# A change to a kernel

A Trainium2 kernel in raw Bass. Each change is traced through the code before it is run; then its result is given, and at the end why.

## The inputs

From the reference program:

~~~python
kernel_name = 'mk_conv_preact_d2_conv_nchw64_r2_a839ab'
~~~

The reference program's inputs, by name, type and shape:

~~~text
x: float32 [32, 32, 56, 56]
L0_conv_weight: float32 [32, 3136, 288]
L0_conv_bias: float32 [32, 3136]
L1_conv_W_emb: float32 [32, 32]
L1_conv_b_emb: float32 [32]
L1_conv_W_att: float32 [64, 1]
L1_conv_b_att: float32 [1]
L1_conv_W_conv: float32 [64, 32]
L1_conv_b_conv: float32 [32]
L1_conv_gamma: float32 [32]
L1_conv_beta: float32 [32]
~~~

## The kernel

This version passes the check below. Parts that the changes do not touch are left out, as marked.

~~~python
from contextlib import ExitStack
import concourse.bass as bass
from concourse import mybir
FP32 = mybir.dt.float32
U32 = mybir.dt.uint32
BF16 = mybir.dt.bfloat16
ALU = mybir.AluOpType
ACT = mybir.ActivationFunctionType
AX = mybir.AxisListType
BATCH, C, H, W = 32, 32, 56, 56
N = H * W
K = 3
IN_DIM = C * K * K
NEIGHBOURS = 16
P = 128
# ... lines 16 to 19 left out
SLOPE = 0.1
# ... lines 21 to 23 left out
QN = N // PER
# ... lines 25 to 28 left out
def gate(engine, sem, value, passed):
    engine.wait_ge(sem, value)
    engine.sem_inc(passed, 1)
def normalise_input(nc, x, xg):
    x_rows = x.rearrange("b c h w -> (b c) (h w)")
    with ExitStack() as stack:
        enter = stack.enter_context
# ... lines 36 to 39 left out
        std = enter(nc.sbuf_tensor("std", [P, 2], FP32))
        scale = enter(nc.sbuf_tensor("scale", [P, 2], FP32))
        shift = enter(nc.sbuf_tensor("shift", [P, 2], FP32))
        eps = enter(nc.sbuf_tensor("eps", [P, 1], FP32))
# ... lines 44 to 67 left out
        def _(dve):
# ... lines 69 to 71 left out
            with dve.Fori(0, GROUPS // 2) as i:
                for par in range(2):
# ... lines 74 to 80 left out
                    nc.vector.reciprocal(scale[:, par:par + 1], std[:, par:par + 1]).then_inc(chain, 1)
                    dve.wait_ge(chain, NCH + 1)
                    nc.vector.scalar_tensor_tensor(shift[:, par:par + 1], moments[:, par, 0:1], -1.0, scale[:, par:par + 1],
                                                   ALU.mult, ALU.mult).then_inc(coef_ready, 1)
                    dve.sem_clear(chain)
        @block.scalar
        def _(act):
            act.sem_inc(normed, x_free_credit)
            act.wait_ge(cleared, 3)
            with act.Fori(0, GROUPS // 2) as i:
                for par in range(2):
                    g = i * 2 + par
                    act.wait_ge(moments_ready, g + 1)
                    nc.scalar.activation(std[:, par:par + 1], moments[:, par, 1:2], ACT.Sqrt, bias=eps[:, 0:1]).then_inc(std_ready, 1)
                    act.wait_ge(coef_ready, g + 1)
                    act.wait_ge(stored[par], 16 * PER * (i + 1))
                    nc.scalar.activation(padded[:, par, :, 1:1 + W], x_in[:, par, :].rearrange("p (h w) -> p h w", w=W),
                                         ACT.Identity, bias=shift[:, par:par + 1], scale=scale[:, par:par + 1]).then_inc(normed, 1)
# ... lines 99 to 115 left out
def convolve(nc, weight, xg, conv):
    SLOTS = 4
# ... lines 118 to 120 left out
    with ExitStack() as stack:
        enter = stack.enter_context
# ... lines 123 to 126 left out
        ident = enter(nc.sbuf_tensor("ident_c", [P, P], FP32))
# ... lines 128 to 139 left out
        passed = enter(nc.semaphore("c_passed"))
# ... lines 141 to 154 left out
        def _(sp):
            def body(row, before, j, r, u):
# ... lines 157 to 163 left out
                for q in range(PER):
                    at = (row * W + j * (2 * SLOTS) + (u * SLOTS + q * QN)) * IN_DIM
                    sp.dma_start(w_in[C * q:C * (q + 1), u, :, :].rearrange("o s i -> o (s i)"),
                                 weight_rows[:, bass.ds(at, SLOTS * IN_DIM)]).then_inc(w_loaded[u], 16)
# ... lines 168 to 174 left out
        def _(pool):
            nc.gpsimd.memset(ident[:], 0.0).then_inc(ident_ready, 1)
            pool.wait_ge(ident_ready, 1)
            nc.gpsimd.affine_select(out=ident[:], in_=ident[:], compare_op=ALU.not_equal, fill=1.0, base=0,
                                    pattern=[[-1, P]], channel_multiplier=1).then_inc(ident_ready, 1)
        @block.tensor
        def _(pe):
# ... lines 182 to 184 left out
            def turn(before, s, u):
                pe.wait_ge(wt_ready, before + (s + 1))
                for k in range(K):
                    last = nc.tensor.transpose(w_ps[0:KC, s, k * P:(k + 1) * P], w_in[:, u, s, k::K], ident[:])
                last.then_inc(turned, 1)
            def body(row, before, j, r, u):
                if u is None:
                    gate(pe, win_loaded[r], (row - r) * (8 * K) + 16 * K, passed)
# ... lines 193 to 208 left out
        def _(act):
            act.sem_inc(wt_ready, WT_FREE)
            def body(row, before, j, r, u):
                if u is None:
                    return
                for s in range(SLOTS):
                    act.wait_ge(turned, before + (s + 1 + TURN_FREE))
                    act.wait_ge(multiplied, before + (s - SLOTS + 1 + MUL_FREE))
                    nc.scalar.activation(w_turned[:, s, :], w_ps[0:KC, s, 0:K * P], ACT.Copy).then_inc(wt_ready, 1)
# ... lines 218 to 232 left out
def prepare(nc, x, conv, bias, W_emb, W_att, feat, unit, base, half_sq, share, table):
    conv_rows, base_rows = conv.rearrange("b c n -> (b c) n"), base.rearrange("b c n -> (b c) n")
    x_rows = x.rearrange("b c h w -> (b c) (h w)")
    TBANK = 3
    TBANKS = -(-TSTEP // TBANK)
    TRING = 4
    TW = PER * ROWLEN
    STORES = 3 + 3 * PER
    with ExitStack() as stack:
        enter = stack.enter_context
# ... lines 243 to 252 left out
        eps = enter(nc.sbuf_tensor("eps_p", [P, 1], FP32))
# ... lines 254 to 273 left out
        feat_ready = enter(nc.semaphore("p_feat"))
        norm_ready = enter(nc.semaphore("p_norm"))
        rnorm_ready = enter(nc.semaphore("p_rnorm"))
        unit_ready = enter(nc.semaphore("p_unit"))
        squares_ready = enter(nc.semaphore("p_squares"))
# ... lines 279 to 285 left out
        mean, var, std, scale, shift, sumsq, norm, rnorm = range(8)
# ... lines 287 to 289 left out
        def _(sp):
            for par in range(2):
                sp.sem_inc(stored[par], 16 * STORES)
            for b in range(PER):
                sp.dma_start(bias_sb[C * b:C * (b + 1), :], bias[:, :]).then_inc(const_loaded, 16)
# ... lines 295 to 320 left out
        def _(dve):
# ... lines 322 to 330 left out
            for b in range(PER):
                nc.vector.tensor_scalar(to_table[C * b:C * (b + 1), b, C:C + 1], half_ps[C * b:C * (b + 1), 0, 1:2],
                                        1.0 - SLOPE, None, ALU.mult).then_inc(chain, 1)
                nc.vector.tensor_scalar(shares[C * b:C * (b + 1), PER + b:PER + b + 1], half_ps[C * b:C * (b + 1), 0, 0:1],
                                        SLOPE, None, ALU.mult).then_inc(chain, 1)
# ... lines 336 to 339 left out
            with dve.Fori(0, GROUPS // 2) as i:
                for par in range(2):
# ... lines 342 to 344 left out
                    nc.vector.tensor_tensor(x1_g, x1_g, x_sb[:, par, :], ALU.add).then_inc(chain, 1)
                    dve.wait_ge(chain, 1)
                    nc.vector.tensor_tensor(x1_g, x1_g, bias_sb[:, :], ALU.add).then_inc(chain, 1)
# ... lines 348 to 353 left out
                    nc.vector.reciprocal(col(par, scale), col(par, std)).then_inc(chain, 1)
                    dve.wait_ge(chain, 3 + NCH)
                    nc.vector.scalar_tensor_tensor(col(par, shift), col(par, mean), -1.0, col(par, scale),
                                                   ALU.mult, ALU.mult).then_inc(coef_ready, 1)
                    dve.wait_ge(feat_ready, g + 1)
                    nc.vector.tensor_tensor(x_sb[:, par, :], x1_g, feat_sb[:, par, :], ALU.add).then_inc(base_ready, 1)
                    dve.wait_ge(norm_ready, g + 1)
                    nc.vector.tensor_scalar(col(par, rnorm), col(par, norm), 1e-12, 1.0 / UNIT_SCALE,
                                            ALU.max, ALU.mult).then_inc(chain, 1)
                    dve.wait_ge(chain, 4 + NCH)
                    nc.vector.reciprocal(col(par, rnorm), col(par, rnorm)).then_inc(rnorm_ready, 1)
# ... lines 365 to 373 left out
        def _(act):
            act.wait_ge(const_ready, 1)
            with act.Fori(0, GROUPS // 2) as i:
                for par in range(2):
                    g = i * 2 + par
                    act.wait_ge(moments_ready, g + 1)
                    nc.scalar.activation(col(par, std), col(par, var), ACT.Sqrt, bias=eps[:, 0:1]).then_inc(std_ready, 1)
                    act.wait_ge(coef_ready, g + 1)
                    nc.scalar.activation(feat_sb[:, par, :], x1_sb[:, par, :], ACT.Identity, bias=col(par, shift),
                                         scale=col(par, scale)).then_inc(feat_ready, 1)
# ... lines 384 to 390 left out
                    nc.scalar.activation(unit_sb[:, par, :], feat_sb[:, par, :], ACT.Copy,
                                         scale=col(par, rnorm)).then_inc(unit_ready, 1)
                    nc.scalar.activation(squares[:, :], feat_sb[:, par, :], ACT.Square,
                                         scale=col(par, rnorm)).then_inc(squares_ready, 1)
# ... lines 395 to 398 left out
                    for c0, n in ((0, 4), (4, 3)):
                        act.wait_ge(half_made, g * NCH + (c0 + n + 1))
                        nc.scalar.activation(half_sb[:, c0 * CH:(c0 + n) * CH].rearrange("p (a b) -> p a b", b=CH),
                                             half_ps[0:2 * PER, 0:n, 0:CH], ACT.Copy).then_inc(half_ready, 1)
                    act.sem_clear(chain_act)
        @block.tensor
        def _(pe):
# ... lines 406 to 409 left out
            with pe.Fori(0, GROUPS // 2) as i:
                for par in range(2):
                    g = i * 2 + par
                    pe.wait_ge(feat_ready, g + 1)
                    for t in range(TBANKS):
# ... lines 415 to 418 left out
                        for k in range(t * TBANK, min((t + 1) * TBANK, TSTEP)):
                            at = (k - t * TBANK) * TW
                            last = nc.tensor.matmul(table_ps[0:TCOLS, t % TRING, at:at + TW],
# ... lines 422 to 447 left out
        enter = stack.enter_context
# ... lines 449 to 474 left out
TILES = -(-N // P)
# ... lines 476 to 478 left out
RING = 5
Y_TILES = 4
Y_GROUPS = -(-TILES // Y_TILES)
SUM_LAG = 4
NORM_LAG = 5
Y_LAG = 6
COPY_LAG = 7
STORE_LAG = 8
class Tile:
    def __init__(self, i, at):
        self.i, self.at = i, at
        here = at % PAIR
        self.par, self.ring, self.half, self.c = here % 2, here % RING, here // TILES, here % TILES
        self.group = self.c // Y_TILES
        self.group_par = (self.half * Y_GROUPS + self.group) % 2
    def count(self, rate=1, extra=0):
        return self.i * (PAIR * rate) + (self.at * rate + extra)
    def same_par(self, rate, extra=0):
        return self.i * (TILES * rate) + (self.at // 2 * rate + extra)
    def batch(self, rate=1, extra=0):
        return self.i * (2 * rate) + (self.at // TILES * rate + extra)
    def pair(self, rate, extra=0):
        return self.i * rate + (self.at // PAIR * rate + extra)
    def groups(self, extra=0):
        return self.i * (2 * Y_GROUPS) + (self.at // TILES * Y_GROUPS + self.group + extra)
    def same_group_par(self, rate, extra=0):
        return self.i * (Y_GROUPS * rate) + ((self.at // TILES * Y_GROUPS + self.group) // 2 * rate + extra)
# ... lines 506 to 508 left out
    def group_at(self):
        first = self.group * Y_TILES * P
        return first, min(Y_TILES * P, N - first)
    def begins_group(self):
        return self.c % Y_TILES == 0
    def ends_group(self):
        return self.c % Y_TILES == Y_TILES - 1 or self.c == TILES - 1
# ... lines 516 to 520 left out
    with engine.Fori(0, BATCH // 2 - 1) as i:
        for k in range(PAIR):
            body(lambda lag: Tile(i, STORE_LAG + k - lag))
    for s in range(STORE_LAG + ALL - PAIR, ALL + STORE_LAG):
        fixed(s)
def attend(nc, feat, unit, pieces, share, table, W_emb, b_emb, W_att, b_att, W_conv, b_conv, y):
    BANK = 512
    SCH = 392
    QUAD = PER * SCH
    KD = C + 1
    PIECES = 3
    KP = C * (PER - 1) + PIECES
    H8 = NEIGHBOURS // 2
    PART = 224
    PARTS = N // PART
    EARLY = PARTS // 2
    POOL_COLS = N // 2
    GROUP = 4
    T_GROUPS = -(-TILES // GROUP)
    T_BANK, SUM_BANK, Y_BANK = 4 * BANK, 6 * BANK, 7 * BANK
    FLAG = Y_BANK + BANK - 1
    Y0 = 32
    NEVER = -3.0e38
    MARGIN = 1.0e12
    TINY = 2.0 ** -22
    OWN = TILES
    STEEP = 1.0 - SLOPE
    LOADS = 2 * PER + 4
    SCORED, SUMMED = 2 * PER, PER
    with ExitStack() as stack:
        enter = stack.enter_context
        points = enter(nc.sbuf_tensor("points", [P, 2, N], FP32))
        halves = enter(nc.sbuf_tensor("halves_a", [KP, 2, N], BF16))
        minus = enter(nc.sbuf_tensor("minus", [KP, P], BF16))
        shares = enter(nc.sbuf_tensor("shares_a", [P, 2, N], FP32))
        rows = enter(nc.sbuf_tensor("rows", [P, 2, TILES + 1, ROWLEN], FP32))
        own = enter(nc.sbuf_tensor("own", [P, 2, TILES + 1], FP32))
# ... lines 558 to 564 stand in the diff
        rest = enter(nc.sbuf_tensor("rest", [P, PARTS * H8], FP32))
        weight8 = enter(nc.sbuf_tensor("weight8", [P, PARTS, H8], FP32))
        best = enter(nc.sbuf_tensor("best", [P, NEIGHBOURS], FP32))
        bound = enter(nc.sbuf_tensor("bound", [P, 2], FP32))
        bound_low = enter(nc.sbuf_tensor("bound_low", [P, 2], FP32))
        over = enter(nc.sbuf_tensor("over", [P, 2], FP32))
        under = enter(nc.sbuf_tensor("under", [P, 2], FP32))
        margin = enter(nc.sbuf_tensor("margin", [P, 2], FP32))
# ... lines 573 to 580 stand in the diff
        ident = enter(nc.sbuf_tensor("ident_a", [P, P], FP32))
        emb_bias = enter(nc.sbuf_tensor("emb_bias", [C + 1, 1], FP32))
        spread = enter(nc.sbuf_tensor("spread", [C + 1, P], FP32))
        att_own = enter(nc.sbuf_tensor("att_own", [C + 1, 1], FP32))
        att_other = enter(nc.sbuf_tensor("att_other", [C + 1, 1], FP32))
        att_bias = enter(nc.sbuf_tensor("att_bias", [P, 1], FP32))
        y_own = enter(nc.sbuf_tensor("y_own", [KD, C], FP32))
        y_agg = enter(nc.sbuf_tensor("y_agg", [P, C], FP32))
        ps = enter(nc.psum_tensor("psum", [P, 8 * BANK], FP32))
        cleared = enter(nc.semaphore("a_cleared"))
        const_loaded = enter(nc.semaphore("a_const"))
        spread_ready = enter(nc.semaphore("a_spread"))
        bias_made = enter(nc.semaphore("a_bias"))
        bias_ready = enter(nc.semaphore("a_bias_ready"))
        ident_ready = enter(nc.semaphore("a_ident"))
        batch0 = enter(nc.semaphore("a_batch0"))
        batch1 = enter(nc.semaphore("a_batch1"))
        scored = enter(nc.semaphore("a_scored"))
        scores_in = enter(nc.semaphore("a_scores_in"))
        own_ready = enter(nc.semaphore("a_own"))
        rises_ready = enter(nc.semaphore("a_rises"))
        logits_ready = enter(nc.semaphore("a_logits"))
        doubt_ready = enter(nc.semaphore("a_doubt"))
# ... lines 604 to 613 stand in the diff
        summed = enter(nc.semaphore("a_summed"))
        agg_ready = enter(nc.semaphore("a_agg"))
        feat0 = enter(nc.semaphore("a_feat0"))
        feat1 = enter(nc.semaphore("a_feat1"))
        y_made = enter(nc.semaphore("a_y_made"))
        y_in = enter(nc.semaphore("a_y_in"))
        y_stored0 = enter(nc.semaphore("a_y_stored0"))
        y_stored1 = enter(nc.semaphore("a_y_stored1"))
        sp_passed = enter(nc.semaphore("a_sp_passed"))
        pe_passed = enter(nc.semaphore("a_pe_passed"))
        dve_passed = enter(nc.semaphore("a_dve_passed"))
        chain = enter(nc.semaphore("a_chain"))
        exact = enter(nc.semaphore("a_exact"))
        block = enter(nc.Block())
        batch_in, feat_in, y_stored = [batch0, batch1], [feat0, feat1], [y_stored0, y_stored1]
        SCORED_FREE, SUMMED_FREE, MASKED_FREE, Y_FREE, FEAT_FREE = 1, 1, 1, 1, 2
        def turned_bank(t, g):
            return T_BANK + (t.par * T_GROUPS + g) % 2 * BANK
        @block.sync
        def _(sp):
            for par in range(2):
                sp.sem_inc(y_stored[par], 16)
            sp.wait_ge(cleared, 6)
            with nc.allow_non_contiguous_dma(reason="a few small weights"):
                sp.dma_start(emb_bias[0:C, :], b_emb.rearrange("(k o) -> k o", o=1)).then_inc(const_loaded, 16)
                sp.dma_start(att_own[0:C, :], W_att[0:C, :]).then_inc(const_loaded, 16)
                sp.dma_start(att_own[C:C + 1, :], b_att.rearrange("(k o) -> k o", o=1)).then_inc(const_loaded, 16)
                sp.dma_start(att_other[0:C, :], W_att[C:2 * C, :]).then_inc(const_loaded, 16)
                sp.dma_start(y_own[0:C, :], W_conv[0:C, :]).then_inc(const_loaded, 16)
                sp.dma_start(y_own[C:C + 1, :], b_conv.rearrange("(o k) -> o k", o=1)).then_inc(const_loaded, 16)
                for b in range(PER):
                    sp.dma_start(y_agg[C * b:C * (b + 1), :], W_conv[C:2 * C, :]).then_inc(const_loaded, 16)
            def load_batch(b, half):
                cols = bass.ds(b * N, N)
                for r in range(PER):
                    sp.dma_start(points[C * r:C * (r + 1), half, :], unit[:, cols]).then_inc(batch_in[half], 16)
                    sp.dma_start(halves[C * r:C * r + PIECES, half, :], pieces[:, cols]).then_inc(batch_in[half], 16)
# ... lines 651 to 656 left out
                    sp.dma_start(rows[:, half, OWN, :], table[bass.ds(b * N + (N - P), P), :]).then_inc(batch_in[half], 16)
            def next_batch(t):
                gate(sp, scored, t.batch(SCORED * TILES, SCORED_FREE), sp_passed)
                gate(sp, masked_ready, t.batch(TILES, MASKED_FREE), sp_passed)
                gate(sp, summed, t.batch(SUMMED * TILES, SUMMED_FREE), sp_passed)
                load_batch(t.batch(1, 1), 1 - t.half)
            def load_features(t):
                gate(sp, y_made, t.groups(FEAT_FREE - 1), sp_passed)
                first, width = t.group_at()
                sp.dma_start(own_feat[0:C, t.group_par, 0:width],
                             feat[:, bass.ds(t.batch(N, first), width)]).then_inc(feat_in[t.group_par], 16)
            def store_y(t):
                gate(sp, y_in, t.groups(Y_FREE + 1), sp_passed)
                first, width = t.group_at()
                sp.dma_start(y[bass.ds(t.batch(), 1), :, first:first + width].rearrange("o c n -> (o c) n"),
                             y_sb[Y0:Y0 + C, t.group_par, 0:width]).then_inc(y_stored[t.group_par], 16)
            def body(tile):
                here = tile(0)
                if here and here.c == 7 and not (isinstance(here.i, int) and here.at > ALL - TILES):
                    next_batch(here)
                if tile(SUM_LAG) and tile(SUM_LAG).begins_group():
                    load_features(tile(SUM_LAG))
                if tile(STORE_LAG) and tile(STORE_LAG).ends_group():
                    store_y(tile(STORE_LAG))
            load_batch(0, 0)
            each_step(sp, body)
            for par in range(2):
                sp.wait_ge(y_stored[par], 16 + 16 * (BATCH * Y_GROUPS // 2))
        @block.gpsimd
        def _(pool):
            pool.wait_ge(cleared, 6)
            nc.gpsimd.affine_select(out=ident[:], in_=ident[:], compare_op=ALU.not_equal, fill=1.0, base=0,
                                    pattern=[[-1, P]], channel_multiplier=1).then_inc(ident_ready, 1)
            def add_slope(t, passed):
                pool.wait_ge(rises_ready, t.count(1, 1))
                if passed is not None:
# ... lines 693 to 698 stand in the diff
                if tile(0):
                    add_slope(tile(0), tile(1))
            each_step(pool, body)
        @block.tensor
        def _(pe):
            pe.sem_inc(scored, SCORED_FREE)
            pe.sem_inc(summed, SUMMED_FREE)
            pe.sem_inc(y_made, FEAT_FREE)
            pe.wait_ge(const_loaded, 16 * (6 + PER))
            pe.wait_ge(spread_ready, 1)
            nc.tensor.matmul(ps[:, 0:1], spread[:], att_own[:], start=True, stop=False)
            nc.tensor.matmul(ps[:, 0:1], spread[:], att_other[:], start=False, stop=True).then_inc(bias_made, 1)
            pe.wait_ge(bias_ready, 1)
            pe.wait_ge(ident_ready, 1)
            def score(t, quad):
                if quad == 0 and t.c == 0:
                    gate(pe, batch_in[t.half], t.pair(16 * LOADS, 16 * LOADS), pe_passed)
                if not (isinstance(t.i, int) and t.at == 0 and quad == 0):
                    gate(pe, scores_in, t.count(2, quad), pe_passed)
                for r in range(PER):
                    at = (quad * PER + r) * SCH
                    nc.tensor.matmul(ps[:, r * BANK:r * BANK + SCH], points[C * r:C * (r + 1), t.half, t.queries()],
                                     points[C * r:C * (r + 1), t.half, at:at + SCH], start=True, stop=False)
                for r in range(PER):
                    at = (quad * PER + r) * SCH
                    nc.tensor.matmul(ps[:, r * BANK:r * BANK + SCH], minus[C * r:C * r + PIECES, :],
                                     halves[C * r:C * r + PIECES, t.half, at:at + SCH], start=False, stop=True).then_inc(scored, 1)
            def add_doubts(t):
                gate(pe, doubt_ready, t.count(1, 1), pe_passed)
                if not (isinstance(t.i, int) and t.at == 0):
                    gate(pe, doubts_in, t.count(), pe_passed)
                nc.tensor.matmul(ps[0:1, FLAG:FLAG + 1], above[:], ones[:], start=True, stop=True).then_inc(doubts_made, 1)
            def turn(t, g):
                if g == 0:
                    gate(pe, exp_ready, t.count(1, 1), pe_passed)
                if g >= 2 or not (isinstance(t.i, int) and t.at == 0):
                    gate(pe, turned_in, t.count(T_GROUPS, g - 1), pe_passed)
                bank = turned_bank(t, g)
                for u in range(min(GROUP, TILES - g * GROUP)):
                    j = g * GROUP + u
                    width = min(P, N - j * P)
# ... lines 740 to 754 stand in the diff
                                            turned_sb[0:width, t.par, j, :], start=j < PER, stop=j + PER >= TILES)
                    if j + PER >= TILES:
                        last.then_inc(summed, 1)
            def convolve_1x1(t):
                gate(pe, agg_ready, t.count(1, 1), pe_passed)
                gate(pe, feat_in[t.group_par], t.same_group_par(16, 16), pe_passed)
                gate(pe, y_in, t.groups(Y_FREE), pe_passed)
                width = t.group_at()[1]
                first = Y_TILES * P - width if t.c < TILES - 1 else P - width
                out = ps[Y0:Y0 + C, Y_BANK:Y_BANK + width]
                nc.tensor.matmul(out, y_agg[:], agg[:, t.group_par, first:first + width], start=True, stop=False)
                nc.tensor.matmul(out, y_own[:], own_feat[:, t.group_par, 0:width], start=False, stop=True).then_inc(y_made, 1)
            def body(tile):
                here, coming, past, older = tile(0), tile(-1), tile(3), tile(SUM_LAG)
                if older:
                    turn(older, 5)
                if coming:
                    score(coming, 0)
                if older:
                    turn(older, 6)
                if past:
                    turn(past, 0)
                if here:
                    add_doubts(here)
                if past:
                    turn(past, 1)
                if coming:
                    score(coming, 1)
                if past:
                    turn(past, 2)
                    turn(past, 3)
                if tile(Y_LAG) and tile(Y_LAG).ends_group():
                    convolve_1x1(tile(Y_LAG))
# ... lines 788 to 794 stand in the diff
        def _(act):
            act.wait_ge(bias_made, 1)
            nc.scalar.activation(att_bias[:], ps[:, 0:1], ACT.Copy, scale=STEEP).then_inc(bias_ready, 1)
            def begin_batch(t):
                act.wait_ge(bias_ready, 1)
                act.wait_ge(batch_in[t.half], t.pair(16 * LOADS, 16 * LOADS))
                nc.scalar.activation(own[:, t.half, 0:TILES - 1], rows[:, t.half, 0:TILES - 1, C], ACT.Identity,
                                     bias=att_bias[:, 0:1]).then_inc(own_ready, 1)
                nc.scalar.activation(own[:, t.half, TILES:TILES + 1], rows[:, t.half, TILES:TILES + 1, C], ACT.Identity,
                                     bias=att_bias[:, 0:1]).then_inc(own_ready, 1)
                act.wait_ge(own_ready, t.batch(2, 2))
            def rise(t, used):
                if used is not None:
                    act.wait_ge(turned, used.count(T_GROUPS, T_GROUPS))
                at = t.c if t.c < TILES - 1 else OWN
                nc.scalar.activation(masked[:, t.ring, :], shares[:, t.half, :], ACT.Relu, bias=own[:, t.half, at:at + 1],
                                     scale=STEEP / SLOPE).then_inc(rises_ready, 1)
            def copy_scores(t, quad, used):
                act.wait_ge(scored, t.count(SCORED, SCORED_FREE + PER * (quad + 1)))
                if used is not None:
                    act.wait_ge(masked_ready, used.count(1, MASKED_FREE + 1))
# ... lines 816 to 830 stand in the diff
                    act.wait_ge(summed, used.count(SUMMED, SUMMED_FREE + SUMMED))
                bank, width = turned_bank(t, g), min(BANK, TILES * P - g * BANK)
                high = P if g < T_GROUPS - 1 else LAST
                nc.scalar.activation(turned_sb[0:high, t.par, g * GROUP:g * GROUP + width // P, :].rearrange("p a b -> p (a b)"),
                                     ps[0:high, bank:bank + width], ACT.Copy).then_inc(turned_in, 1)
            def body(tile):
                coming, past, older = tile(-1), tile(3), tile(SUM_LAG)
                if older:
                    copy_turned(older, 6)
                if coming:
                    copy_scores(coming, 0, tile(1))
                if past:
                    copy_turned(past, 0, tile(5))
                    copy_turned(past, 1)
                if coming:
                    if coming.c == 0:
                        begin_batch(coming)
                    rise(coming, tile(RING - 1))
                if past:
                    copy_turned(past, 2)
                if coming:
                    copy_scores(coming, 1, None)
# ... lines 853 to 859 stand in the diff
                    copy_turned(past, 4)
                    copy_turned(past, 5)
            each_step(act, body)
        @block.vector
        def _(dve):
            dve.sem_inc(y_in, Y_FREE)
            dve.sem_inc(masked_ready, MASKED_FREE)
            for t, value in ((ident, 0.0), (emb_bias, 1.0), (att_own, 0.0), (att_other, 0.0)):
                nc.vector.memset(t[:], value).then_inc(cleared, 1)
            nc.vector.memset(spread[:], 1.0).then_inc(chain, 1)
            nc.vector.memset(ones[:], 1.0).then_inc(cleared, 1)
            nc.vector.memset(minus[:], -1.0).then_inc(chain, 1)
            nc.vector.memset(own_feat[C:KD, :, :], 1.0).then_inc(cleared, 1)
            nc.vector.memset(weight8[:], 1.0).then_inc(chain, 1)
            for k in range(2):
                nc.vector.memset(over[:, k:k + 1], 1.0 + (k + 1) * TINY).then_inc(chain, 1)
                nc.vector.memset(under[:, k:k + 1], 1.0 - (k + 1) * TINY).then_inc(chain, 1)
                nc.vector.memset(margin[:, k:k + 1], (k + 1) * MARGIN).then_inc(chain, 1)
            dve.wait_ge(const_loaded, 16 * (6 + PER))
            dve.wait_ge(chain, 9)
            nc.vector.memset(weight8[:, :, H8 - 1:H8], float(NEIGHBOURS)).then_inc(chain, 1)
            nc.vector.tensor_scalar(spread[:], spread[:], emb_bias[:, 0:1], None, ALU.mult).then_inc(spread_ready, 1)
            dve.wait_ge(chain, 10)
            dve.sem_clear(chain)
            steps = [0]
            def step(instruction):
                instruction.then_inc(chain, 1)
                steps[0] += 1
                return steps[0]
            def clear_chain():
                dve.wait_ge(chain, steps[0])
                dve.sem_clear(chain)
                steps[0] = 0
            def search(t, quad):
                gate(dve, scores_in, t.count(2, quad + 1), dve_passed)
                for c in range(quad * EARLY, (quad + 1) * EARLY):
                    n = step(nc.vector.max(found[:, t.par, c, :], scores[:, t.par, c * PART:(c + 1) * PART]))
                return n
            def ask_doubts(t):
                dve.wait_ge(doubts_made, t.count(1, 1))
                nc.vector.tensor_scalar(doubts[:], ps[0:1, FLAG:FLAG + 1], float(P * NEIGHBOURS), None, ALU.subtract).then_inc(doubts_in, 1)
            def settle_doubts(t):
                gate(dve, doubts_in, t.count(1, 1), dve_passed)
                in_doubt = dve.value_load(doubts[0:1, 0:1], min_val=0, max_val=1 << 20)
                s = scores[:, t.par, :]
                with dve.If(in_doubt > 0):
                    nc.vector.match_replace(s, best[:, 0:H8], s, NEVER).then_inc(exact, 1)
                    dve.wait_ge(exact, 1)
                    nc.vector.max(best[:, H8:NEIGHBOURS], s).then_inc(exact, 1)
                    dve.wait_ge(exact, 2)
                    nc.vector.match_replace(s, best[:, H8:NEIGHBOURS], s, NEVER).then_inc(exact, 1)
                    dve.wait_ge(exact, 3)
                    nc.vector.tensor_scalar(s, s, -1.0, None, ALU.mult).then_inc(exact, 1)
                    nc.vector.memset(bound[:], 1.0e38).then_inc(exact, 1)
                with dve.Else():
                    dve.sem_inc(exact, 5)
                dve.wait_ge(exact, 5)
                dve.sem_clear(exact)
            def bar(t):
                low, high = scores[:, t.par, 0:POOL_COLS], scores[:, t.par, POOL_COLS:N]
                step(nc.vector.tensor_scalar(low, low, bound[:, 0:1], 0.0, ALU.subtract, ALU.min))
                return step(nc.vector.scalar_tensor_tensor(high, high, bound[:, 0:1], shares[:, t.half, POOL_COLS:N],
                                                           ALU.subtract, ALU.min))
            def mask(n, t):
# ... lines 924 to 949 stand in the diff
                dve.wait_ge(chain, n)
                n = step(nc.vector.max(best[:, 0:H8], found_all))
                dve.wait_ge(chain, n)
                n = step(nc.vector.match_replace(rest[:], best[:, 0:H8], found_all, NEVER))
                dve.wait_ge(chain, n)
                n = step(nc.vector.max(best[:, H8:NEIGHBOURS], rest[:]))
                dve.wait_ge(chain, n)
                n = step(nc.vector.scalar_tensor_tensor(bound_low[:], over[:], last, margin[:], ALU.mult, ALU.subtract))
                dve.wait_ge(chain, n)
                n = step(nc.vector.scalar_tensor_tensor(bound[:], under[:], last, bound_low[:], ALU.mult, ALU.min))
                dve.wait_ge(chain, n)
                nc.vector.scalar_tensor_tensor(rest[:], found_all, bound[:, 1:2], weight8[:].rearrange("p a b -> p (a b)"),
                                               ALU.is_ge, ALU.mult, accum_out=above[:, 0:1]).then_inc(doubt_ready, 1)
            def body(tile):
                here, coming = tile(0), tile(-1)
                if here:
# ... lines 966 to 977 stand in the diff
                    search(coming, 0)
                if here:
                    settle_doubts(here)
                    mask(bar(here), here)
                clear_chain()
            each_step(dve, body)
def normalise_output(nc, y, base, gamma, beta, out):
    y_rows = y.rearrange("b c n -> (b c) n")
    base_rows = base.rearrange("b c n -> (b c) n")
    out_rows = out.rearrange("b c h w -> (b c) (h w)")
    with ExitStack() as stack:
        enter = stack.enter_context
        y_all = enter(nc.sbuf_tensor("y_all", [P, GROUPS, N], FP32))
        base_sb = enter(nc.sbuf_tensor("base_sb", [P, 4, N], FP32))
        stats = enter(nc.sbuf_tensor("stats_o", [P, GROUPS * NCH, 6], FP32))
        moments = enter(nc.sbuf_tensor("moments_o", [P, 2], FP32))
        small = enter(nc.sbuf_tensor("small_o", [P, 8], FP32))
        affine = enter(nc.sbuf_tensor("affine", [P, 2], FP32))
        average = enter(nc.sbuf_tensor("average", [P, P], FP32))
        average_ps = enter(nc.psum_tensor("average_ps", [P, 2], FP32))
        cleared = enter(nc.semaphore("o_cleared"))
        const_loaded = enter(nc.semaphore("o_const"))
        average_ready = enter(nc.semaphore("o_average"))
        chain = enter(nc.semaphore("o_chain"))
        averaged = enter(nc.semaphore("o_averaged"))
        std_ready = enter(nc.semaphore("o_std"))
        coef_ready = enter(nc.semaphore("o_coef"))
        relu_ready = enter(nc.semaphore("o_relu"))
        added = enter(nc.semaphore("o_added"))
        y_loaded = [enter(nc.semaphore(f"o_y{g}")) for g in range(GROUPS)]
        base_loaded = [enter(nc.semaphore(f"o_b{g}")) for g in range(GROUPS)]
        stored = [enter(nc.semaphore(f"o_s{g}")) for g in range(GROUPS)]
        block = enter(nc.Block())
        mean, second, dev, std, scale, shift, eps, var = range(8)
        def col(i):
            return small[:, i:i + 1]
# ... lines 1014 to 1037 left out
        def _(dve):
# ... lines 1039 to 1055 left out
            link(nc.vector.tensor_tensor(col(second), col(dev), col(dev), ALU.mult))
            link(nc.vector.tensor_tensor(col(second), col(second), moments[:, 1:2], ALU.add))
# ... lines 1058 to 1062 left out
            link(nc.vector.reciprocal(col(scale), col(std)))
            dve.wait_ge(const_loaded, 16 * 2 * PER)
            link(nc.vector.tensor_tensor(col(scale), col(scale), affine[:, 0:1], ALU.mult))
            link(nc.vector.tensor_tensor(col(shift), col(scale), col(mean), ALU.mult))
            link(nc.vector.tensor_tensor(col(shift), affine[:, 1:2], col(shift), ALU.subtract))
            dve.sem_inc(coef_ready, 1)
            for g in range(GROUPS):
                dve.wait_ge(relu_ready, g + 1)
                dve.wait_ge(base_loaded[g], 16)
                nc.vector.tensor_tensor(y_all[:, g, :], y_all[:, g, :], base_sb[:, g % 4, :], ALU.add).then_inc(added, 1)
# ... lines 1073 to 1080 left out
        def _(act):
            act.wait_ge(cleared, 3)
            nc.scalar.activation(col(std), col(var), ACT.Sqrt, bias=col(eps)).then_inc(std_ready, 1)
            act.wait_ge(coef_ready, 1)
            for g in range(GROUPS):
                nc.scalar.activation(y_all[:, g, :], y_all[:, g, :], ACT.Relu, bias=col(shift), scale=col(scale)).then_inc(relu_ready, 1)
def build(nc, x, weight, bias, W_emb, b_emb, W_att, b_att, W_conv, b_conv, gamma, beta, out):
# ... lines 1088 to 1095 left out
    prepare(nc, x, conv, bias, W_emb, W_att, feat, unit, base, half_sq, share, table)
# ... lines 1097 to 1119 left out
~~~

## The check

Each version is built for the chip and then run in the instruction-level simulator with its race detector on. The run must end, and the outputs must be finite and agree with the reference within bounds. A version can fail by a data race, a semaphore race, a deadlock, NaN or inf, wrong values, a read of memory that it has not written, or a refusal by the build. The simulator fills memory that was never written with NaN and refuses most reads of bytes that still belong to an earlier tile.

## Change 1, to the kernel above

~~~diff
--- before.py
+++ after.py
@@ -558,7 +558,6 @@
         masked = enter(nc.sbuf_tensor("masked", [P, RING, N], FP32))
         scores = enter(nc.sbuf_tensor("scores", [P, 2, N], FP32))
         turned_sb = enter(nc.sbuf_tensor("turned_sb", [P, 2, TILES, P], FP32))
-        top = enter(nc.sbuf_tensor("top", [P, 1], FP32))
         minus_top = enter(nc.sbuf_tensor("minus_top", [P, RING], FP32))
         total = enter(nc.sbuf_tensor("total", [P, RING], FP32))
         found = enter(nc.sbuf_tensor("found", [P, 2, PARTS, H8], FP32))
@@ -573,8 +572,7 @@
         above = enter(nc.sbuf_tensor("above", [P, 1], FP32))
         doubts = enter(nc.sbuf_tensor("doubts", [1, 1], U32))
         ones = enter(nc.sbuf_tensor("ones", [P, 1], FP32))
-        inverse = enter(nc.sbuf_tensor("inverse", [P, RING], FP32))
-        inverse_sb = enter(nc.sbuf_tensor("inverse_sb", [P, P], FP32))
+        total_sb = enter(nc.sbuf_tensor("total_sb", [P, P], FP32))
         agg = enter(nc.sbuf_tensor("agg", [P, 2, Y_TILES * P], FP32))
         own_feat = enter(nc.sbuf_tensor("own_feat", [KD, 2, Y_TILES * P], FP32))
         y_sb = enter(nc.sbuf_tensor("y_sb", [Y0 + C, 2, Y_TILES * P], FP32))
@@ -604,10 +602,8 @@
         doubts_made = enter(nc.semaphore("a_doubts_made"))
         doubts_in = enter(nc.semaphore("a_doubts_in"))
         masked_ready = enter(nc.semaphore("a_masked"))
-        inverse_ready = enter(nc.semaphore("a_inverse"))
-        inverse_made = enter(nc.semaphore("a_inverse_made"))
-        inverse_in = enter(nc.semaphore("a_inverse_in"))
-        top_ready = enter(nc.semaphore("a_top"))
+        total_made = enter(nc.semaphore("a_total_made"))
+        total_in = enter(nc.semaphore("a_total_in"))
         exp_ready = enter(nc.semaphore("a_exp"))
         turned = enter(nc.semaphore("a_turned"))
         turned_in = enter(nc.semaphore("a_turned_in"))
@@ -693,6 +689,8 @@
                     pool.wait_ge(masked_ready, passed.count(1, MASKED_FREE + 1))
                 width = POOL_COLS // 2
                 for k in range(2):
+                    if k == 1:
+                        pool.wait_ge(doubts_in, t.count(1, 1))
                     m = masked[:, t.ring, k * width:(k + 1) * width]
                     nc.gpsimd.tensor_tensor(m, m, shares[:, t.half, k * width:(k + 1) * width], ALU.add).then_inc(logits_ready, 1)
             def body(tile):
@@ -740,15 +738,15 @@
                     last = nc.tensor.transpose(ps[0:width, bank + u * P:bank + (u + 1) * P],
                                                masked[:, t.ring, j * P:j * P + width], ident[:])
                 last.then_inc(turned, 1)
-            def spread_inverse(t):
+            def spread_total(t):
                 if not (isinstance(t.i, int) and t.at == 0):
                     gate(pe, agg_ready, t.count(), pe_passed)
-                gate(pe, inverse_ready, t.count(1, 1), pe_passed)
-                nc.tensor.matmul(ps[:, SUM_BANK + P:SUM_BANK + 2 * P], inverse[:, t.ring:t.ring + 1].to_broadcast([P, P]), ident[:],
-                                 start=True, stop=True).then_inc(inverse_made, 1)
+                gate(pe, exp_ready, t.count(1, 1), pe_passed)
+                nc.tensor.matmul(ps[:, SUM_BANK + P:SUM_BANK + 2 * P], total[:, t.ring:t.ring + 1].to_broadcast([P, P]), ident[:],
+                                 start=True, stop=True).then_inc(total_made, 1)
             def aggregate(t):
                 gate(pe, turned_in, t.count(T_GROUPS, T_GROUPS), pe_passed)
-                gate(pe, inverse_in, t.count(1, 1), pe_passed)
+                gate(pe, total_in, t.count(1, 1), pe_passed)
                 for j in range(TILES):
                     width, q = min(P, N - j * P), C * (j % PER)
                     last = nc.tensor.matmul(ps[q:q + C, SUM_BANK:SUM_BANK + P], rows[0:width, t.half, j, 0:C],
@@ -788,7 +786,7 @@
                 if past:
                     turn(past, 4)
                 if older:
-                    spread_inverse(older)
+                    spread_total(older)
                     aggregate(older)
             each_step(pe, body)
         @block.scalar
@@ -816,15 +814,20 @@
                 nc.scalar.activation(scores[:, t.par, quad * QUAD:(quad + 1) * QUAD].rearrange("p (a b) -> p a b", b=SCH),
                                      ps[:, 0:PER * BANK].rearrange("p (a b) -> p a b", b=BANK)[:, :, 0:SCH],
                                      ACT.Copy).then_inc(scores_in, 1)
-            def copy_inverse(t, used):
-                act.wait_ge(inverse_made, t.count(1, 1))
+            def copy_total(t, used):
+                act.wait_ge(total_made, t.count(1, 1))
                 if used is not None:
                     act.wait_ge(agg_ready, used.count(1, 1))
-                nc.scalar.activation(inverse_sb[:], ps[:, SUM_BANK + P:SUM_BANK + 2 * P], ACT.Copy).then_inc(inverse_in, 1)
+                nc.scalar.activation(total_sb[:], ps[:, SUM_BANK + P:SUM_BANK + 2 * P], ACT.Copy).then_inc(total_in, 1)
             def exponentiate(t):
-                act.wait_ge(top_ready, t.count(1, 1))
-                nc.scalar.activation(masked[:, t.ring, :], masked[:, t.ring, :], ACT.Exp, bias=minus_top[:, t.ring:t.ring + 1],
+                act.wait_ge(masked_ready, t.count(1, MASKED_FREE + 1))
+                nc.scalar.activation(masked[:, t.ring, :], masked[:, t.ring, :], ACT.Exp, bias=minus_top[:, t.ring:t.ring + 1], scale=-1.0,
                                      accum_out=total[:, t.ring:t.ring + 1]).then_inc(exp_ready, 1)
+            def copy_y(t):
+                act.wait_ge(y_made, t.groups(FEAT_FREE + 1))
+                act.wait_ge(y_stored[t.group_par], t.same_group_par(16, 16))
+                width = t.group_at()[1]
+                nc.scalar.activation(y_sb[Y0:Y0 + C, t.group_par, 0:width], ps[Y0:Y0 + C, Y_BANK:Y_BANK + width], ACT.Copy).then_inc(y_in, 1)
             def copy_turned(t, g, used=None):
                 act.wait_ge(turned, t.count(T_GROUPS, g + 1))
                 if used is not None:
@@ -853,7 +856,9 @@
                 if past:
                     copy_turned(past, 3)
                 if older:
-                    copy_inverse(older, tile(SUM_LAG + 1))
+                    copy_total(older, tile(SUM_LAG + 1))
+                if tile(COPY_LAG) and tile(COPY_LAG).ends_group():
+                    copy_y(tile(COPY_LAG))
                 if tile(1):
                     exponentiate(tile(1))
                 if past:
@@ -924,26 +929,16 @@
                 gate(dve, logits_ready, t.count(2, 2), dve_passed)
                 dve.wait_ge(chain, n)
                 m = masked[:, t.ring, :]
-                nc.vector.tensor_tensor_reduce(m, m, scores[:, t.par, :], 1.0, NEVER, ALU.add, ALU.max, top[:, 0:1]).then_inc(masked_ready, 1)
-            def negate_top(t):
-                dve.wait_ge(masked_ready, t.count(1, MASKED_FREE + 1))
-                nc.vector.tensor_scalar(minus_top[:, t.ring:t.ring + 1], top[:], -1.0, None, ALU.mult).then_inc(top_ready, 1)
-            def invert_total(t):
-                dve.wait_ge(exp_ready, t.count(1, 1))
-                nc.vector.reciprocal(inverse[:, t.ring:t.ring + 1], total[:, t.ring:t.ring + 1]).then_inc(inverse_ready, 1)
+                nc.vector.tensor_tensor_reduce(m, m, scores[:, t.par, :], -1.0, -NEVER, ALU.add, ALU.min,
+                                               minus_top[:, t.ring:t.ring + 1]).then_inc(masked_ready, 1)
             def normalise(t):
                 dve.wait_ge(summed, t.count(SUMMED, SUMMED_FREE + SUMMED))
-                gate(dve, inverse_in, t.count(1, 1), dve_passed)
+                gate(dve, total_in, t.count(1, 1), dve_passed)
                 if t.begins_group():
                     gate(dve, y_made, t.groups(FEAT_FREE - 1), dve_passed)
                 at = t.c % Y_TILES * P
-                nc.vector.tensor_tensor(agg[:, t.group_par, at:at + P], ps[:, SUM_BANK:SUM_BANK + P], inverse_sb[:],
+                nc.vector.tensor_tensor(agg[:, t.group_par, at:at + P], ps[:, SUM_BANK:SUM_BANK + P], total_sb[:],
                                         ALU.mult).then_inc(agg_ready, 1)
-            def copy_y(t):
-                dve.wait_ge(y_made, t.groups(FEAT_FREE + 1))
-                dve.wait_ge(y_stored[t.group_par], t.same_group_par(16, 16))
-                width = t.group_at()[1]
-                nc.vector.tensor_copy(y_sb[Y0:Y0 + C, t.group_par, 0:width], ps[Y0:Y0 + C, Y_BANK:Y_BANK + width]).then_inc(y_in, 1)
             def merge(t, n):
                 found_all = found[:, t.par, :, :].rearrange("p a b -> p (a b)")
                 last = best[:, NEIGHBOURS - 1:NEIGHBOURS]
@@ -966,12 +961,6 @@
                     merge(here, search(here, 1))
                 if tile(NORM_LAG):
                     normalise(tile(NORM_LAG))
-                if tile(1):
-                    negate_top(tile(1))
-                if tile(COPY_LAG) and tile(COPY_LAG).ends_group():
-                    copy_y(tile(COPY_LAG))
-                if tile(3):
-                    invert_total(tile(3))
                 if here:
                     ask_doubts(here)
                 if coming:
~~~

### Trace

1. Hunks in order.
   - `top` is dropped; `minus_top` and `total` stay at `[P, RING]`.
   - `inverse` and `inverse_sb` go; `total_sb` `[P, P]` arrives.
   - Semaphores `inverse_ready`, `inverse_made`, `inverse_in` and `top_ready` go; `total_made` and `total_in` arrive.
   - Pool `add_slope`: `wait_ge(doubts_in, t.count(1, 1))` before the second half.
   - PE: `spread_inverse` becomes `spread_total`, gated on `exp_ready`, with `total` as stationary operand; `aggregate` gates on `total_in`.
   - ACT: `copy_total`, `exponentiate` with `scale=-1.0`, and a new `copy_y` reading PSUM bank 7, placed between `copy_total` and `exponentiate`.
   - DVE: the mask reduction uses scale -1.0, `ALU.min` and output `minus_top`; `negate_top`, `invert_total` and `copy_y` are removed; `normalise` waits on `total_in` and reads `total_sb`.

2. Names and space: is any removed name still used in printed lines? `top`, `inverse`, `inverse_sb` and their semaphores occur only in replaced lines. SBUF shrinks by `top` (4 bytes a partition) and `inverse` (20 bytes); `total_sb` has the size of `inverse_sb`. That closes.

3. The mask. `tensor_tensor_reduce(m, m, scores, -1.0, -NEVER, ALU.add, ALU.min, minus_top[...])` writes m' = -(m + s) and takes the minimum, started at 3.0e38. For logits 2, 5 and -1e12, m' is -2, -5 and 1e12, and the minimum is -5, which is minus the top. The Trainium skill gives ACTIVATE as `func(scale * in + bias)`, so exp(-m' + minus_top) gives exp(-3), 1 and 0. The signs agree and no overflow arises; the largest term is 1, so `total` is at least 1.

4. Can ACT read `minus_top` early? The DVE increments `masked_ready` on the reduction itself, and `exponentiate` waits `t.count(1, MASKED_FREE + 1)`: 2 for tile 0, of which 1 is the initial credit. Can the DVE overwrite ring slot 0 at tile 5 while ACT still uses tile 0's? `mask` for tile 5 gates on `logits_ready`, which needs Pool, which needs `rises_ready` for tile 5. `rise` there waits for all seven `turned` counts of tile 0 (`used` is `tile(RING - 1)` seen from the step whose coming tile is 5), and `turn` gates on tile 0's `exp_ready`. The chain closes it.

5. `total`. The accumulator output belongs to the ACTIVATE that increments `exp_ready`, and PE gates on `exp_ready` at `t.count(1, 1)`, so tile 0 needs 1. Reuse: at ACT step 6 `exponentiate` handles tile 5, slot 0. In that step `copy_total` for tile 2 has already waited `total_made` >= 3, which covers PE's read of slot 0 for tile 0. Closed for a middle trip by the same offset of lags.

6. Bank 6. `spread_total` for tile t gates on `agg_ready` >= t, so the DVE has finished reading the preceding sum. ACT copies after `total_made`; `aggregate` gates on `total_in` before writing the other columns. The DVE reads only after `summed` and `total_in`. `total_sb` is rewritten only after `agg_ready` of the preceding tile. No two engines meet in that bank.

7. `copy_y` on ACT: does bank 7 collide with the flag? `copy_y` reads partitions 32 to 63; `add_doubts` writes partition 0 and `ask_doubts` reads it. The Trainium skill's PSUM page permits two engines in different quadrants of one bank. Next group's `convolve_1x1` gates on `y_in`, now raised after ACT's read. `y_sb` reuse keeps its `y_stored` wait.

8. `y_in` is now raised by two engines: the DVE once at the start, then ACT. Can ACT's increment meet PE's first wait of 1? ACT's first waits `y_made` >= 3, where 2 is credit, so it needs PE's first convolution, which stands after that gate. The DVE credit alone meets it. SP's first wait is 2 and needs both. Closed.

9. Order and deadlock.
   - At ACT step k, `copy_y` needs PE's convolution of tile k-7, done in PE step k-1. The `copy_total` just before it already needed PE step k, so nothing later is demanded. The credited `y_stored` for the second-last group is at least five tiles old (ends at c = 19, 23, 24).
   - Pool's new wait on `doubts_in` for t needs DVE `ask_doubts(t)`, which stands before `mask(t)`; that needs PE `add_doubts(t)` and DVE `merge(t)`. Neither needs the second Pool half. The next `doubts_in` increment comes after `mask(t)`, which needs both halves. No cycle.

10. What does `normalise` compute? The unnormalised sum in bank 6 is the sum of rows times exp(logit - top), per query. Old code multiplied by `inverse_sb`, spread from `reciprocal(... total ...)`. New code: `spread_total` multiplies the broadcast `total` by `ident`, giving total[n] in every row; `copy_total` uses plain `ACT.Copy`; `normalise` then runs `ps[:, SUM_BANK:SUM_BANK + P], total_sb[:], ALU.mult`. Is a reciprocal taken elsewhere? `invert_total` is removed, and neither copy, matmul nor `exponentiate` inverts. The operator line is unchanged context and still says `ALU.mult`.

11. Size of the effect. A softmax with e.g. terms 1, 0.5 and 0.5 has total 2; the sum should be halved but is doubled, a factor total squared = 4. With 16 neighbours of near-equal logits total approaches 16 and the factor 256. Could later normalisation hide it? `convolve_1x1` adds an unscaled `own_feat` term to it, and `total` differs per query, so a per-channel affine in `normalise_output` cannot undo it. All numbers remain finite.

12. Forecast. The synchronisation of each moved access closes, and operands stay legal. The remaining fault is certain on every schedule: the aggregate is multiplied by the softmax denominator rather than divided by it. Finite wrong values are expected.

Verdict before the run: it gives wrong values (chance of passing: 4 in 100).

### Result

The version deadlocked.

~~~text
DeadlockException: Deadlock detected!
simulate(): machine quiescent with 6 timeline(s) still parked — deadlock:
  Core 0: PE waits for ACT, ACT waits for PE.
  The program has branches, so an instruction said to be still to come may never run.
  Core 0: PE is stuck at I-6396 (EventSemaphore, just before kernel.py:763): a_y_in (Sem176) is 6 and must be >= 7. ACT I-14654 (Activation, kernel.py:830) adds 1 on each pass of its loop, and ACT is stuck in that loop at I-15672; 27 more instructions would add to it.
  Core 0: ACT is stuck at I-15672 (EventSemaphore, just before kernel.py:821): a_total_made (Sem166) is 26 and must be >= 27. PE I-3681 (Matmult, kernel.py:745) adds 1 on each pass of its loop, and PE is stuck in that loop at I-6396; 95 more instructions would add to it.
  Core 0: DVE is stuck at I-20756 (EventSemaphore, just before kernel.py:940): a_summed (Sem171) is 105 and must be >= 109. PE I-3707 (Matmult, kernel.py:752) adds 1 on each pass of its loop, and PE is stuck in that loop at I-6396; 383 more instructions would add to it.
  Core 0: SP is stuck at I-2089 (EventSemaphore, just before kernel.py:667): a_y_in (Sem176) is 6 and must be >= 7. ACT I-14654 (Activation, kernel.py:830) adds 1 on each pass of its loop, and ACT is stuck in that loop at I-15672; 27 more instructions would add to it.
  Core 0: PL is stuck at I-2622 (TensorTensor, kernel.py:695): a_doubts_in (Sem164) is 31 and must be >= 32. DVE I-18929 (TensorScalarPtr, kernel.py:905) adds 1 on each pass of its loop, and DVE is stuck in that loop at I-20756; 91 more instructions would add to it.
~~~

## Trying a fix

PE stops in `convolve_1x1` on `a_y_in` 6, needing 7; ACT stops in `copy_total` on `a_total_made` 26, needing 27. Groups end at c = 23 and 24. In step 30, PE convolves tile 24 before `spread_total(26)`; its gate needs the copy of tile 23's group. ACT's step 30 reaches `copy_total(26)` before `copy_y` for tile 23. Each waits for the other's later instruction; placing the moved `copy_y` after `copy_total` set this off. DVE, SP and Pool follow. ACT must copy Y before waiting for the total. Swapping there leaves PE's order intact. Step 10's separate value fault also holds: `normalise` must invert `total_sb` before `ALU.mult`. An in-place reciprocal there retains the spread total and needs no restored semaphore.

~~~diff
--- before.py
+++ after.py
@@ -856,8 +856,8 @@
                 if past:
                     copy_turned(past, 3)
+                if tile(COPY_LAG) and tile(COPY_LAG).ends_group():
+                    copy_y(tile(COPY_LAG))
                 if older:
                     copy_total(older, tile(SUM_LAG + 1))
-                if tile(COPY_LAG) and tile(COPY_LAG).ends_group():
-                    copy_y(tile(COPY_LAG))
                 if tile(1):
                     exponentiate(tile(1))
@@ -938,4 +938,6 @@
                     gate(dve, y_made, t.groups(FEAT_FREE - 1), dve_passed)
                 at = t.c % Y_TILES * P
+                n = step(nc.vector.reciprocal(total_sb[:], total_sb[:]))
+                dve.wait_ge(chain, n)
                 nc.vector.tensor_tensor(agg[:, t.group_par, at:at + P], ps[:, SUM_BANK:SUM_BANK + P], total_sb[:],
                                         ALU.mult).then_inc(agg_ready, 1)
~~~

Tile 23's convolution belongs to PE step 29, so ACT can copy it in step 30 and release tile 24 before demanding `spread_total(26)`. The reciprocal follows `total_in`; its chain wait orders the multiply, and `agg_ready` still guards ACT's overwrite. It adds one counted chain step to each body that normalises, cleared at the end. The main risks are a race hidden by the deadlock, or an error in the reduction's scale and minimum. Chance of passing: 86 in 100.

The patched version passed the check.

The pass bears out the swap and shows that the reciprocal's chain wait raises no race; the patched version was not run on a chip. It cures the cycle. Both hunks ran together, so neither is proven alone: that `ALU.mult` by `total_sb` fails without the reciprocal rests on the code. The patch takes back a part of the change: DVE again runs a reciprocal per tile, now over `[P, P]` instead of `[P, 1]`.

## Why change 1 failed

The deciding rule comes from the code: two in-order streams must not each wait for an increment that stands behind the other's wait. Before the change DVE ran `copy_y` behind `normalise(tile(NORM_LAG))`, which at step 30 needed tile 25's sums, from PE's step 29, so PE's step 30 was not needed. A chip would hang too; the Trainium skill's hang page names unsatisfiable semaphore waits as a cause.

The trace in hindsight. Step 9 went wrong: "The `copy_total` just before it already needed PE step k, so nothing later is demanded." It assumed that PE could always reach `spread_total` in step k, without checking what PE waits for earlier in that step. Step 7 had quoted the gate, "Next group's `convolve_1x1` gates on `y_in`, now raised after ACT's read", and used it only as protection. Step 12 carried the error on with "The synchronisation of each moved access closes", so its forecast of finite wrong values missed the deadlock.

Step 9 itself lists the group ends 23 and 24, but only for `y_stored`. With the printed lags, PE's convolution of 24 falls at 24 + 6 = 30 and ACT's copy of 23 at 23 + 7 = 30. Four-tile groups leave at least four steps between convolutions, so the full groups do not show the cycle.

Steps 10 and 11 hold by the code: the product with `total_sb` lacked a reciprocal. The failing run stopped before any output was checked, and the patched version mends both faults at once, so no run shows the wrong values themselves.

To carry over. When an instruction moves to another engine's in-order stream, list the waits ahead of it there and the waits ahead of their producers on the other engines, up to that step. Do this also at the short last group, where successive groups end only one tile apart.
